# A change to a kernel

A Trainium2 kernel in raw Bass for eight cores. Each change is traced through the code before it is run; then its result is given, and at the end why.

## The inputs

From the reference program:

~~~python
kernel_name = 'mk_xattn_ffn_d4_seqx_r8_2d1d85'
~~~

The reference program's inputs, by name, type and shape, before any split over the cores:

~~~text
x: float32 [16, 64, 512]
ctx_4096: float32 [16, 64, 512]
mask_BxSxS2_ff0: float32 [16, 64, 64]
mask_1x1xSxS2_ff0: float32 [1, 1, 64, 64]
L0_xattn_Wq_w: float32 [512, 512]
L0_xattn_Wq_b: float32 [512]
L0_xattn_Wk_w: float32 [512, 512]
L0_xattn_Wk_b: float32 [512]
L0_xattn_fn_w: float32 [512]
L0_xattn_qn_w: float32 [512]
L0_xattn_kn_w: float32 [512]
L0_ffn_base_W: float32 [512, 512]
L0_ffn_gate_W: float32 [28, 512]
L0_ffn_lora_A: float32 [28, 8, 512]
L0_ffn_lora_B: float32 [28, 512, 8]
L1_xattn_wq: float32 [512, 4096]
L1_xattn_wk: float32 [512, 1024]
L1_xattn_wv: float32 [512, 1024]
L1_xattn_wo: float32 [4096, 512]
L1_ffn_weight_packed: int32 [8192, 16]
L1_ffn_weight_scale: float16 [8192, 1]
L1_ffn_weight_var_mask: bool [8192]
L1_ffn_bias: float32 [512]
L2_xattn_Wq: float32 [4096, 512]
L2_xattn_Wk: float32 [1024, 512]
L2_xattn_Wv: float32 [1024, 512]
L2_xattn_Wo: float32 [512, 4096]
L2_xattn_q_norm_w: float32 [128]
L2_xattn_k_norm_w: float32 [128]
L2_ffn_router_w: float32 [4, 512]
L2_ffn_A: float32 [4, 16, 512]
L2_ffn_B: float32 [4, 512, 16]
L3_xattn_Wq: float32 [512, 4096]
L3_xattn_Wk: float32 [512, 512]
L3_xattn_Wv: float32 [512, 512]
L3_xattn_Wo: float32 [4096, 512]
L3_ffn_W_base: float32 [512, 512]
L3_ffn_b_base: float32 [512]
L3_ffn_A_w: float32 [16, 512]
L3_ffn_B_w: float32 [512, 16]
L3_ffn_router_w: float32 [8, 512]
L3_ffn_cores: float32 [8, 16, 16]
~~~

## The kernel

This version passes the check below. Parts that the changes do not touch are left out, as marked.

~~~python
from contextlib import ExitStack
import concourse.bass as bass
import numpy as np
from concourse import mybir
F32 = mybir.dt.float32
F32R = mybir.dt.float32r
F16 = mybir.dt.float16
I32 = mybir.dt.int32
U32 = mybir.dt.uint32
U8 = mybir.dt.uint8
ALU = mybir.AluOpType
ACT = mybir.ActivationFunctionType
AX_X = mybir.AxisListType.X
P = 128
CORES = 8
B, S, D = 16, 64, 512
BPC = B // CORES
KC = D // P
HD = 128
HEADS = 32
GH = 4
GROUPS = HEADS // GH
NEG = -1.0e30
NKV = 8 * HD
C_BLK, C_COS, C_SIN, C_IOTA, C_END = 0, 128, 256, 384, 416
LAYERS = ("L1", "L2", "L3")
LAG_Q, LAG_S, LAG_P, LAG_O = 1, 2, 3, 4
STEPS = GROUPS + LAG_O
class Ffn:
    def __init__(self, name, phase, base, bias, experts, rank, mix, scale):
        self.name, self.phase, self.base, self.bias, self.experts, self.rank = name, phase, base, bias, experts, rank
        self.mix, self.scale = mix, scale
        self.wide = experts * rank
        self.chunks = 2 if self.wide > P else 1
        self.chunk = self.wide // self.chunks if self.chunks > 1 else P
        self.down = (rank if mix else self.wide) + experts
F0 = Ffn("F0", 1, True, False, 28, 8, False, 2.0)
F1 = Ffn("F1", 3, True, True, 0, 0, False, 1.0)
F2 = Ffn("F2", 5, False, False, 4, 16, False, 4.0)
F3 = Ffn("F3", 7, True, True, 8, 16, True, 2.0)
FFNS = {f.name: f for f in (F0, F1, F2, F3)}
VALUE_STEPS = (1, 2)
def layer_blocks(lay):
    out = []
    for i in range(STEPS):
        if i < GROUPS:
            out.append((lay, "q", i))
        if lay == "L2" and i in VALUE_STEPS:
            out.append(("L2", "v", VALUE_STEPS.index(i)))
        if 0 <= i - LAG_O:
            out.append((lay, "o", i - LAG_O))
    return out
STREAM = [("L0", "k"), ("L0", "q"), ("L1", "k", 0), ("L1", "k", 1), ("L1", "v", 0), ("F0", "base"), ("L1", "v", 1)] + layer_blocks("L1")
STREAM += [("L2", "k", 0), ("F1", "base"), ("L2", "k", 1)] + layer_blocks("L2")
STREAM += [("L3", "k", "ctx"), ("L3", "v", "ctx")] + layer_blocks("L3") + [("F3", "base")]
def weight_of(block):
    return block[:2] if block[2:] in (("ctx",), ("x",)) else block
WEIGHTS = list(dict.fromkeys(weight_of(b_) for b_ in STREAM if b_[0] != "F1"))
F1_BLOCK = STREAM.index(("F1", "base"))
RING, HIGH = 10, 4
ROWS_IN = 6
PLAIN_QUERIES = {"L0": 1, "L1": 4, "L2": 4, "L3": 1}
SPLIT_OUTPUTS = {"L1": (), "L2": (4, 5, 6), "L3": (4, 5, 6, 7)}
def native(block):
    if block[1] == "q":
        return len(block) == 2 or block[2] < PLAIN_QUERIES[block[0]]
    if block[1] == "o":
        return block[2] not in SPLIT_OUTPUTS[block[0]]
    return block[1] == "base" or block[0] in ("L0", "L1")
SPLITTED = [b_ for b_ in STREAM if not native(b_)]
SPLIT_AT = {("L1", i_): ("L1", "q", i_ + 2) for i_ in range(2, 6)}
SPLIT_AT.update({("L2", i_): ("L2", "q", i_ + 4) for i_ in range(4)})
SPLIT_AT.update({("L2", i_): ("L2", "o", i_) for i_ in (4, 5, 6)})
SPLIT_AT.update({("L3", i_): ("L3", "q", i_ + 3) for i_ in range(1, 5)})
SPLIT_AT.update({("L3", i_): ("L3", "o", i_ - 1) for i_ in (5, 6, 7, 8)})
SPLIT_AT.update({("L1", 8): ("L2", "k", 0), ("L1", 9): ("L2", "k", 1), ("L1", 10): ("L2", "v", 0), ("L2", 8): ("L3", "k", "ctx"), ("L2", 9): ("L3", "v", "ctx")})
BLOCK = KC * D
VALUES = [("L2", "v", 0), ("L2", "v", 1)]
DENSE = [b_ for b_ in STREAM if b_[1] in ("k", "q", "v") and b_ not in VALUES]
X_BLOCKS = [("L3", "k", "x"), ("L3", "v", "x")]
DENSE[DENSE.index(("L3", "q", 1)):DENSE.index(("L3", "q", 1))] = X_BLOCKS
GATES = ["F0", "F2", "F3"]
for f_, before_ in (("F0", ("L1", "v", 0)), ("F2", ("L3", "k", "ctx")), ("F3", ("L3", "q", GROUPS - 1))):
    DENSE.insert(DENSE.index(before_) + 1, (f_, "gate"))
SPLIT_PHASES = [2, 4, 6]
TURNS = [("x", 0), ("L0", "k"), ("L0", "q"), ("x", 1), ("L1", "k", 0), ("x", 2), ("L1", "k", 1)]
TURNS += [("L1", "q", g_) for g_ in range(GROUPS)]
TURNS += [("x", 3), ("L2", "k", 0), ("x", 4), ("L2", "k", 1)] + [("L2", "q", g_) for g_ in range(GROUPS)]
TURNS += [("x", 5), ("L3", "k", "ctx"), ("x", 6), ("L3", "q", 0), ("L3", "k", "x")] + [("L3", "q", g_) for g_ in range(1, GROUPS)] + [("x", 7)]
NORMED = [d_ for d_ in DENSE if d_[0] == "L2" and d_[1] in "kq"]
ROWS = [t_ for t_ in TURNS if t_[0] in ("L0", "L1", "L2", "L3")]
ROTATED = [t_ for t_ in ROWS if t_[0] == "L1"]
POOL_ADDS = [("L1", "k", 1)] + [("L1", "q", g_) for g_ in range(LAG_O, GROUPS)]
GROUP_USES = {lay_: [(lay_, g_) for g_ in range(GROUPS)] for lay_ in LAYERS}
SCORES = ["L0"] + GROUP_USES["L1"] + GROUP_USES["L2"] + GROUP_USES["L3"] + ["F3"]
PTURNS = ["L0", "F0"] + GROUP_USES["L1"] + GROUP_USES["L2"] + ["F2"] + GROUP_USES["L3"] + ["F3"]
OUTS = GROUP_USES["L1"] + GROUP_USES["L2"] + GROUP_USES["L3"]
SPLIT_OUTS = [u_ for u_ in OUTS if u_[1] in SPLIT_OUTPUTS[u_[0]]]
SUMS = ["L0", "F0", "L1", "F1", "L2", "F2", "L3", "F3"]
def build(nc, a, out):
    with ExitStack() as ctx:
        def sb(name, cols, dt=F32):
            return ctx.enter_context(nc.sbuf_tensor(name, [P, cols], dt))
        def sem(name):
            return ctx.enter_context(nc.semaphore(name))
        o_banks = ctx.enter_context(nc.psum_tensor("o_banks", [P, 2 * 512], F32))
        bank = [ctx.enter_context(nc.psum_tensor(f"bank{i}", [P, 512], F32)) for i in range(6)]
        dense_bank, turn_bank, score_bank, pt_bank, sum_bank = bank[0:2], bank[2], bank[3], bank[4], bank[5]
        o_by_batch = o_banks[:, :].rearrange("p (b f) -> p b f", b=BPC)[:, :, 0:256]
# ... lines 110 to 113 left out
        for i in range(RING):
            with nc.sbuf_tensor(f"w_ring{i}", [P, BLOCK], F32) as loaded_block:
                ring.append(loaded_block)
            low.append(sb(f"w_low{i}", BLOCK, F32R))
        high = [sb(f"w_high{i}", BLOCK, F32R) for i in range(HIGH)]
        l0_rows = sb("l0_rows", 2 * D)
        c_nat, feat = l0_rows[:, 0:D], l0_rows[:, D:2 * D]
        x32 = c_nat
        gate_w = sb("gate_w", KC * F0.down)
        identity, cst = sb("identity", P), sb("cst", C_END)
        bias_rows = {"F1": sb("bias_F1", D), "F3": sb("bias_F3", D)}
        row_in = bias_rows["F1"][0:ROWS_IN, :]
        cT32 = sb("cT32", KC * P)[:, :].rearrange("p (c r) -> p c r", c=KC)
        m1, m2 = sb("m1", 4 * S), sb("m2", 4 * S)
        with nc.sbuf_tensor("up_F0", [P, 2 * D], F32) as up_f0:
            up = {"F0": up_f0}
        oT_lo = [sb(f"oT_lo{i}", GH * P, F32R)[:, :].rearrange("p (h r) -> p h r", h=GH) for i in range(2)]
        up.update({"F2": sb("up_F2", D), "F3": sb("up_F3", D)})
        cores = sb("cores", P)
        rows = [sb(f"rows{i}", D) for i in range(2)]
        rope_a, rope_b = sb("rope_a", D), sb("rope_b", D)
        squares, bk_row = rope_b, rope_a[:, :]
        kT = [sb(f"kT{i}", NKV) for i in range(2)]
        v = [sb(f"v{i}", NKV) for i in range(2)]
        qT = [sb(f"qT{i}", GH * P) for i in range(2)]
        s_sb = sb("s_sb", 512)
        probs = [sb(f"probs{i}", 512) for i in range(2)]
        pT = [sb(f"pT{i}", 512) for i in range(2)]
        xT32 = probs[0][:, :].rearrange("p (c r) -> p c r", c=KC)
        oT, oT_hi = [], []
        for i in range(2):
            with nc.sbuf_tensor(f"oT{i}", [P, GH * P], F32) as whole_output:
                oT.append(whole_output[:, :].rearrange("p (h r) -> p h r", h=GH))
            oT_hi.append(sb(f"oT_hi{i}", GH * P, F32R)[:, :].rearrange("p (h r) -> p h r", h=GH))
        hm = sb("hm", 2 * P)
        mT = sb("mT", P)
        packed, scale16, mask_words = sb("packed", 2 * D, I32), sb("scale16", 2 * D, F16), sb("mask_words", D // 2, I32)
        nib, scales = up["F0"][:, :].bitcast(I32), l0_rows[:, :]
        mask8 = mask_words[:, :].bitcast(U8)
        small = sb("small", 192)
        idx8 = sb("idx8", 8, U32)
        ident = identity[:, :]
        blk = cst[:, C_BLK:C_BLK + P]
        iota = cst[:, C_IOTA:C_IOTA + 32]
        stats, mv, rstd = small[:, 0:6], small[:, 6:8], small[:, 8:9]
        mx, sm, rc = small[:, 12:16], small[:, 16:20], small[:, 20:24]
        ss, rn = small[:, 24:28], small[:, 28:32]
        feat_ss, feat_r = small[:, 32:33], small[:, 33:34]
        ss0 = {"q": small[:, 34:35], "k": small[:, 35:36]}
        r0 = {"q": small[:, 36:37], "k": small[:, 37:38]}
        eps5, eps6, eps_q = small[:, 9:10], small[:, 10:11], small[:, 11:12]
        qk_w = small[:, 48:52]
        lg, top8, idxf = small[:, 56:88], small[:, 88:96], small[:, 96:98]
        gate_d, gate_e, gate_a, gate_r = [small[:, 98 + i:99 + i] for i in range(4)]
        norm_w, tables = small[:, 162:163], small[:, 164:188]
        fn_t, _, _, qn_t, kn_t, norms = [tables.rearrange("p (c r) -> p r c", r=ROWS_IN)[:, i, :] for i in range(ROWS_IN)]
        gates, gates2 = small[:, 104:132], small[:, 132:160]
        s_x, s_ctx, s_ident, s_cst, s_rows = sem("x_loaded"), sem("ctx_loaded"), sem("ident_loaded"), sem("cst_loaded"), sem("rows_loaded")
        s_up0, s_f1, s_up, s_gate = sem("up_F0_loaded"), sem("f1_loaded"), sem("up_loaded"), sem("gate_loaded")
        s_mask, s_bias = sem("masks_loaded"), [sem("bias_F1_loaded"), sem("bias_F3_loaded")]
        s_out = sem("out_stored")
        loaded = [sem(f"loaded{i}") for i in range(RING)]
        f1_ready = sem("f1_ready")
        w_hi, w_lo = sem("w_hi"), sem("w_lo")
        dense_full, dense_free = sem("dense_full"), [sem(f"dense_free{i}") for i in range(2)]
        rows_ready, turn_full, turn_free = sem("rows_ready"), sem("turn_full"), sem("turn_free")
        ctx_turned, ctx_plain, ctx_hi, ctx_lo, feat_turned = sem("ctx_turned"), sem("ctx_plain"), sem("ctx_hi"), sem("ctx_lo"), sem("feat_turned")
        tables_full, tables_ready = sem("tables_full"), sem("tables_ready")
        rows_spread, bk_copied, k_biased = sem("rows_spread"), sem("bk_copied"), sem("l0_k_biased")
        xn_ready, x_added, sum_full = sem("xn_ready"), sem("x_added"), sem("sum_full")
        s_full, s_free, s_shift, s_exp = sem("scores_full"), sem("scores_free"), sem("scores_shifted"), sem("scores_exp")
# ... lines 185 to 195 left out
        def nth(uses, use):
            return uses.index(use) + 1
        def slot_loads(n):
            return len([m for m in range(n + 1) if m % RING == n % RING and m != F1_BLOCK])
        def at(*block_):
            return STREAM.index(block_)
        def summed(name):
            if name in LAYERS:
                return wo_done, nth(OUTS, (name, GROUPS - 1))
            return sum_full, nth([u for u in SUMS if u not in LAYERS], name)
        def used(n):
            block_ = STREAM[n]
            if block_[2:] == ("ctx",):
                block_ = block_[:2] + ("x",)
            if block_[1] == "o":
                return wo_done, nth(OUTS, (block_[0], block_[2]))
            if block_[1] == "base":
                return summed(block_[0])
            if block_ in VALUES:
                return v_full, nth(VALUES, block_)
            return dense_full, nth(DENSE, block_)
        HALVES = [slice(0, BLOCK // 2), slice(BLOCK // 2, BLOCK)]
        def high_area(n):
            return high[SPLITTED.index(STREAM[n]) % HIGH][:, :]
        def low_area(n):
            return low[n % RING][:, :]
        def by_chunk(area):
            return area.rearrange("p (c n) -> p c n", c=KC)
        def heads(ap):
            return ap.rearrange("p (h d) -> p h d", h=GH)
        def turned(ap):
            return ap.rearrange("p (c r) -> p c r", r=P)
        x_banks = (turn_bank, pt_bank)
        def l3_rows(of):
            return [(b if of == "x" else 1 - b, slice(b * S, (b + 1) * S)) for b in range(BPC)]
        def plain_x_ready(phase, j):
            return (turn_free, nth(TURNS, ("x", phase))) if j else (x_plain, phase + 1)
        spread = {"fn": o_banks[:, D:2 * D], "bk": sum_bank[:, :]}
        def split_in(lay, i):
            return [at(*SPLIT_AT[lay, i])] if (lay, i) in SPLIT_AT else []
        def last_group(lay):
            return lay, GROUPS - 1
        def phase_of(use):
            return SUMS.index(use if use in SUMS else use[0])
        def scored(use):
            return s_full, nth(SCORES, use)
        block = ctx.enter_context(nc.Block())
        @block.sync
        def _(sp):
            sp.dma_start(x[:, :], a["x"]).then_inc(s_x, 16)
            sp.dma_start(c_nat, a["ctx"]).then_inc(s_ctx, 16)
            for n, name in enumerate(STREAM):
                if name == ("L1", "k", 0):
                    sp.dma_start(cst[:, :], a["cst"]).then_inc(s_cst, 16)
                if name == ("F0", "base"):
                    sp.dma_start(gate_w[:, :], a["gF0"]).then_inc(s_gate, 16)
                if name == ("L1", "v", 1):
                    sp.dma_start(up["F0"][0:F0.chunk, :], a["upF0"]).then_inc(s_up0, 16)
                if name == ("L1", "q", 2):
                    sp.dma_start(m1[:, :], a["m1"]).then_inc(s_mask, 16)
# ... lines 256 to 260 left out
                if name == ("L1", "o", 2):
                    sp.dma_start(up["F2"][:, :], a["upF2"]).then_inc(s_up, 16)
                    sp.dma_start(up["F3"][:, :], a["upF3"]).then_inc(s_up, 16)
                    sp.dma_start(cores[:, :], a["cores"]).then_inc(s_up, 16)
                if name in (("L1", "q", 7), ("L3", "q", 4)):
                    f = F2 if name[0] == "L1" else F3
                    sp.wait_ge(dense_full, nth(DENSE, ((F0 if f is F2 else F2).name, "gate")))
                    sp.dma_start(gate_w[:, 0:KC * f.down], a["g" + f.name]).then_inc(s_gate, 16)
                if name == ("L1", "o", 3):
# ... lines 270 to 296 left out
        def _(act):
            def high_half(n, j):
                m = SPLITTED.index(STREAM[n])
                if j == 0:
                    act.wait_ge(loaded[n % RING], 16 * slot_loads(n))
                if j == 0 and m >= HIGH:
                    act.wait_ge(*used(STREAM.index(SPLITTED[m - HIGH])))
                half = HALVES[j]
                nc.scalar.activation(high_area(n)[:, half], ring[n % RING][:, half], ACT.Copy).then_inc(w_hi, 1)
            def high_w(n):
                high_half(n, 0)
                high_half(n, 1)
            steps = [0]
            def chain(ins):
                steps[0] += 1
                ins.then_inc(act_step, 1)
                act.wait_ge(act_step, steps[0])
            def root(dst, src, scale, eps, done):
                chain(nc.scalar.activation(dst, src, ACT.Ln, scale=scale, bias=eps))
                nc.scalar.activation(dst, dst, ACT.Exp, scale=-0.5).then_inc(done, 1)
            def norm_x(phase):
                act.wait_ge(var_x, phase + 1)
                root(rstd, mv[:, 1:2], 1.0, eps5, root_x)
            def norm_heads(use):
                act.wait_ge(var_heads, nth(NORMED, use))
                root(rn, ss, 1.0 / HD, eps5, root_heads)
            def by_half(area, j):
                return area[:, j * 2:j * 2 + 2, :]
            def x_turned(phase, j):
                if j == 0:
                    act.wait_ge(x_half, phase + 1)
                else:
                    act.wait_ge(turn_full, nth(TURNS, ("x", phase)))
                return turned(x_banks[j][:, 0:2 * P])
            def high_x(phase):
                act.wait_ge(*plain_x_ready(phase, 1))
                nc.scalar.activation(xT[0], turned(x32), ACT.Copy).then_inc(x_hi, 1)
            def plain_x(phase):
                for j in range(2):
                    src = x_turned(phase, j)
                    dst = xT32 if phase == 0 else turned(x32)
                    nc.scalar.activation(by_half(dst, j), src, ACT.Copy).then_inc(turn_free if j else x_plain, 1)
            def copy_turned(use, dst, src, scale=1.0):
                act.wait_ge(turn_full, nth(TURNS, use))
                nc.scalar.activation(dst, src, ACT.Copy, scale=scale).then_inc(turn_free, 1)
            def turned_keys(lay, j):
                use = (lay, "k", j)
                src = heads(turn_bank[:, :])
                if lay != "L3":
                    if lay == "L2":
                        act.wait_ge(norm_ready, 1)
                    copy_turned(use, heads(kT[LAYERS.index(lay)][:, j * D:(j + 1) * D]), src, norm_w if lay == "L2" else 1.0)
                    return
                act.wait_ge(*scored(last_group("L1")))
                act.wait_ge(turn_full, nth(TURNS, use))
                dst = kT[0][:, :].rearrange("p (h b k) -> p h b k", h=4, b=BPC)
                for i, (b, place) in enumerate(l3_rows(j)):
                    ins = nc.scalar.activation(dst[:, :, b, place], src[:, :, i * S:(i + 1) * S], ACT.Copy, scale=float(HD) ** -0.5)
# ... lines 355 to 371 left out
            def square_heads(use):
                n = DENSE.index(use)
                act.wait_ge(dense_full, n + 1)
                act.wait_ge(rows_ready, ROWS.index(use))
                nc.scalar.activation(squares[:, :], dense_bank[n % 2][:, :], ACT.Square).then_inc(squared, 1)
            def exp_scores(use, width, scale, total=None):
                act.wait_ge(s_shift, nth(SCORES, use))
                sv = s_sb[:, 0:width]
                if use[0] == "L3":
                    for j in range(4):
                        part = slice(j * P, (j + 1) * P)
                        ins = nc.scalar.activation(s_sb[:, part], score_bank[:, part], ACT.Exp, bias=mx[:, j:j + 1], accum_out=sm[:, j:j + 1])
                    ins.then_inc(s_exp, 1)
                elif total is None:
                    nc.scalar.activation(sv, sv, ACT.Exp, scale=scale).then_inc(s_exp, 1)
                else:
                    nc.scalar.activation(sv, sv, ACT.Exp, scale=scale, accum_out=total).then_inc(s_exp, 1)
            def copy_probs(use, width=512, rows_=P, scale=1.0):
                n = PTURNS.index(use)
                act.wait_ge(pt_full, n + 1)
                if n >= 2 and PTURNS[n - 2] in OUTS:
                    act.wait_ge(o_full, nth(OUTS, PTURNS[n - 2]))
                elif n >= 2:
                    act.wait_ge(*summed(PTURNS[n - 2]))
                nc.scalar.activation(pT[n % 2][0:rows_, 0:width], pt_bank[0:rows_, 0:width], ACT.Copy, scale=scale).then_inc(pt_ready, 1)
            def copy_o(use):
                n = OUTS.index(use)
                act.wait_ge(o_full, n + 1)
                if n >= 2:
                    act.wait_ge(wo_done, n - 1)
                dst = (oT_hi if use in SPLIT_OUTS else oT)[n % 2].rearrange("p h (b r) -> p b h r", b=BPC)
                nc.scalar.activation(dst, o_by_batch.rearrange("p b (h r) -> p b h r", h=GH), ACT.Copy).then_inc(o_copied, 1)
# ... lines 404 to 420 left out
            def l0_rows_of(j):
                return rows[ROWS.index(("L0", j)) % 2][:, :]
# ... lines 423 to 441 left out
            def ffn(f, between=None):
                act.wait_ge(gate_in, ("F0", "F2", "F3").index(f.name) + 1)
                if f.mix:
                    nc.scalar.activation(gates[:, 0:f.experts], gates[:, 0:f.experts], ACT.Exp, accum_out=gate_a).then_inc(gate_out, 1)
                else:
                    nc.scalar.activation(gate_e, gate_d, ACT.Exp).then_inc(gate_out, 1)
                if between:
                    between()
                copy_probs(f.name, f.chunks * P, f.chunk, 1.0 if f.mix else f.scale)
                if f.mix:
                    act.wait_ge(s_full, nth(SCORES, f.name))
                    nc.scalar.activation(mT[:, :], score_bank[:, 0:P], ACT.Copy, scale=f.scale).then_inc(mx_ready, 1)
            def copy_queries(use):
                n = OUTS.index(use)
                if n >= 2:
                    act.wait_ge(*scored(OUTS[n - 2]))
                copy_turned((use[0], "q", use[1]), qT[n % 2][:, :].rearrange("p (b h r) -> p h b r", b=BPC, h=GH),
                            turn_bank[:, :].rearrange("p (h b r) -> p h b r", h=GH, b=BPC))
# ... lines 460 to 565 left out
        def _(dve):
            steps = [0]
            def mark(ins):
                steps[0] += 1
                ins.then_inc(dve_step, 1)
                return steps[0]
            def chain(ins):
                dve.wait_ge(dve_step, mark(ins))
            def low_w(n):
                m = SPLITTED.index(STREAM[n])
                dve.wait_ge(w_hi, 2 * m + 2)
                nc.vector.tensor_tensor(low_area(n), ring[n % RING][:, :], high_area(n).bitcast(F32), ALU.subtract).then_inc(w_lo, 1)
            def low_x(phase):
                dve.wait_ge(x_hi, SPLIT_PHASES.index(phase) + 1)
                nc.vector.tensor_tensor(xT[1], turned(x32), xT[0].bitcast(F32), ALU.subtract).then_inc(x_lo, 1)
            def layer_norm(phase, between=None):
                chain(nc.vector.bn_stats(stats, x[:, :]))
                nc.vector.bn_aggr(mv, stats).then_inc(var_x, 1)
                if between:
                    between()
                dve.wait_ge(root_x, phase + 1)
                if phase >= 1:
                    dve.wait_ge(turn_full, nth(TURNS, ("x", phase - 1)))
                nc.vector.tensor_scalar(xn[:, :], x[:, :], mv[:, 0:1], rstd, ALU.subtract, ALU.mult).then_inc(xn_ready, 1)
            def add_sum(name, biases=0):
                if biases:
                    dve.wait_ge(bias_added, biases)
                dve.wait_ge(*summed(name))
                nc.vector.tensor_tensor(x[:, :], sum_bank[:, :], x[:, :], ALU.add).then_inc(x_added, 1)
                dve.wait_ge(x_added, nth(SUMS, name))
            def rows_of(use):
                n = ROWS.index(use)
                if n >= 1:
                    dve.wait_ge(rows_ready, n)
                if n >= 2:
                    dve.wait_ge(turn_full, nth(TURNS, ROWS[n - 2]))
                return rows[n % 2][:, :]
# ... lines 603 to 619 left out
            def norm_heads(use):
                n = DENSE.index(use)
                dst = rows_of(use)
                dve.wait_ge(squared, 3 + nth(NORMED, use))
                nc.vector.tensor_reduce(ss, heads(squares[:, :]), AX_X, ALU.add).then_inc(var_heads, 1)
                dve.wait_ge(root_heads, nth(NORMED, use))
                nc.vector.tensor_tensor(heads(dst), heads(dense_bank[n % 2][:, :]), rn.unsqueeze(2).to_broadcast([P, GH, HD]), ALU.mult)\
                    .then_inc(rows_ready, 1)
                dve.wait_ge(rows_ready, nth(ROWS, use))
                dve.sem_inc(dense_free[n % 2], 1)
            def copy_rows(use):
                n = DENSE.index(use)
                dst = rows_of(use)
                dve.wait_ge(dense_full, n + 1)
                nc.vector.tensor_copy(dst, dense_bank[n % 2][:, :]).then_inc(rows_ready, 1)
                dve.wait_ge(rows_ready, nth(ROWS, use))
                dve.sem_inc(dense_free[n % 2], 1)
            def take_rows(use):
                {"L1": rope, "L2": norm_heads, "L3": copy_rows}[use[0]](use)
            def gates_top2(f, bank_):
                e, w = f.experts, f.wide
                if e < 8:
                    chain(nc.vector.memset(lg[:, e:8], -3.0e38))
# ... lines 643 to 650 left out
                first = mark(nc.vector.tensor_scalar(gates[:, 0:e], iota[:, 0:e], idxf[:, 0:1], None, ALU.is_equal))
                dve.wait_ge(gate_out, 1 + ("F0", "F2").index(f.name))
                total = mark(nc.vector.tensor_scalar(gate_a, gate_e, 1.0, None, ALU.add))
                second = mark(nc.vector.tensor_scalar(gates2[:, 0:e], iota[:, 0:e], idxf[:, 1:2], gate_e, ALU.is_equal, ALU.mult))
# ... lines 655 to 659 left out
            def gates_all(f, bank_):
                e, r = f.experts, f.rank
                chain(nc.vector.tensor_reduce(gate_d, bank_[:, r:r + e], AX_X, ALU.max))
                nc.vector.tensor_scalar(gates[:, 0:e], bank_[:, r:r + e], gate_d, None, ALU.subtract).then_inc(gate_in, 1)
                dve.wait_ge(gate_out, 3)
                chain(nc.vector.reciprocal(gate_r, gate_a))
                return bank_[:, 0:r].unsqueeze(1).to_broadcast([P, e, r])
            def middle(f):
                n = DENSE.index((f.name, "gate"))
                dve.wait_ge(dense_full, n + 1)
                dve.wait_ge(zeroed, 1)
                h = (gates_all if f.mix else gates_top2)(f, dense_bank[n % 2])
                e = f.experts
                nc.vector.scalar_tensor_tensor(out=hm[:, 0:f.wide].rearrange("p (e r) -> p e r", e=e), in0=h, scalar=gate_r,
                                               in1=gates[:, 0:e].unsqueeze(2).to_broadcast([P, e, f.rank]),
                                               op0=ALU.mult, op1=ALU.mult).then_inc(p_ready, 1)
                dve.wait_ge(p_ready, nth(PTURNS, f.name))
                dve.sem_inc(dense_free[n % 2], 1)
            def f1_nibbles(part):
                if part:
                    chain(nc.vector.tensor_scalar(packed[:, :], packed[:, :], 15, None, ALU.bitwise_and))
                else:
                    chain(nc.vector.tensor_scalar(nib, packed[:, :], 4, 15, ALU.logical_shift_right, ALU.bitwise_and))
            def f1_scales(part):
                if part:
                    chain(nc.vector.tensor_tensor(scales, scale16[:, :], scales, ALU.mult))
                else:
                    dve.wait_ge(s_f1, 3 * 16)
                    chain(nc.vector.tensor_scalar(scales, mask8, 0.5, 0.5, ALU.mult, ALU.add))
            def f1_weight(half):
                dve.wait_ge(*used(F1_BLOCK - RING))
                dst = ring[F1_BLOCK % RING][:, HALVES[half]].rearrange("p (s n) -> p s n", s=2)
                of_half = slice(half * D, (half + 1) * D)
                for part, src in enumerate((packed[:, :], nib)):
                    nc.vector.scalar_tensor_tensor(out=dst[:, part, :], in0=src[:, of_half], scalar=-8.0, in1=scales[:, of_half],
                                                   op0=ALU.add, op1=ALU.mult).then_inc(f1_ready, 1)
            dve.wait_ge(s_x, 16)
# ... lines 697 to 737 left out
            def attend(lay):
                wide = lay == "L3"
                w = P if wide else S
                sv = s_sb[:, 0:4 * w].rearrange("p (j k) -> p j k", j=4)
                def shift_scores(use):
                    dve.wait_ge(p_ready, PTURNS.index(use))
                    dve.wait_ge(s_full, nth(SCORES, use))
                    src = score_bank[:, 0:4 * w].rearrange("p (j k) -> p j k", j=4)
                    if not wide:
                        m = m1 if lay == "L1" else m2
                        nc.vector.scalar_tensor_tensor(out=s_sb[:, 0:4 * w], in0=score_bank[:, 0:4 * w], scalar=float(HD) ** -0.5, in1=m[:, :],
                                                       op0=ALU.mult, op1=ALU.add).then_inc(s_free, 1)
                        dve.wait_ge(s_free, nth(SCORES, use))
                        src = sv
                    if wide:
                        nc.vector.tensor_reduce(mx, src, AX_X, ALU.max, negate=True).then_inc(s_shift, 1)
                        return
                    chain(nc.vector.tensor_reduce(mx, src, AX_X, ALU.max))
                    nc.vector.tensor_tensor(sv, src, mx.unsqueeze(2).to_broadcast([P, 4, w]), ALU.subtract).then_inc(s_shift, 1)
                def low_o(use):
                    n = OUTS.index(use)
                    dve.wait_ge(o_copied, n + 1)
                    hi, lo = [o[n % 2].rearrange("p h (b r) -> p b h r", b=BPC) for o in (oT_hi, oT_lo)]
                    nc.vector.tensor_tensor(lo, o_by_batch.rearrange("p b (h r) -> p b h r", h=GH), hi.bitcast(F32), ALU.subtract).then_inc(o_lo, 1)
                def probabilities(use):
                    dve.wait_ge(s_exp, nth(SCORES, use))
                    if not wide:
                        chain(nc.vector.tensor_reduce(sm, sv, AX_X, ALU.add))
                    chain(nc.vector.reciprocal(rc, sm))
                    n = OUTS.index(use)
                    if n >= 2:
                        dve.wait_ge(pt_full, nth(PTURNS, OUTS[n - 2]))
                    dst = probs[n % 2][:, 0:4 * w].rearrange("p (j k) -> p j k", j=4)
                    nc.vector.tensor_tensor(dst, sv, rc.unsqueeze(2).to_broadcast([P, 4, w]), ALU.mult).then_inc(p_ready, 1)
                for i in range(STEPS):
                    lead = i < (LAG_O if lay == "L2" else 2)
                    if lay != "L1" and LAG_O <= i:
                        if LAG_O < i < GROUPS:
                            for n in split_in(lay, i - 1):
                                low_w(n)
                        if i <= GROUPS:
                            shift_scores((lay, i - LAG_S))
                            if i < GROUPS:
                                take_rows((lay, "q", i))
                            probabilities((lay, i - LAG_S))
                        if i + 1 - LAG_O in SPLIT_OUTPUTS[lay]:
                            low_o((lay, i + 1 - LAG_O))
                        if i == GROUPS:
                            shift_scores((lay, i + 1 - LAG_S))
                            probabilities((lay, i + 1 - LAG_S))
                        if i >= GROUPS:
                            for n in split_in(lay, i - 1):
                                low_w(n)
                        continue
                    if 0 <= i - LAG_S < GROUPS and not (lay == "L2" and i < LAG_O):
                        shift_scores((lay, i - LAG_S))
                    if wide and i == 0:
                        low_x(6)
                    if i < GROUPS:
                        take_rows((lay, "q", i))
                    if i == 1 and not wide:
                        low_x({"L1": 2, "L2": 4}[lay])
                    if lead and lay == "L1" or wide and i == 1:
                        for n in split_in(lay, i):
                            low_w(n)
                    if wide and i == 0:
                        low_w(at("L3", "q", 1))
                        take_rows(("L3", "k", "x"))
                        low_w(at("L3", "q", 2))
                        n = DENSE.index(("L3", "v", "x"))
                        dve.wait_ge(dense_full, n + 1)
                        for b, place in l3_rows("x"):
                            ins = nc.vector.tensor_copy(v[0][place, b * D:(b + 1) * D], dense_bank[n % 2][place, :])
                        ins.then_inc(dense_free[n % 2], 1)
                        low_w(at("L3", "q", 3))
                    if 0 <= i - LAG_S < GROUPS:
                        probabilities((lay, i - LAG_S))
                    if lay == "L1" and LAG_S <= i < GROUPS or wide and LAG_S <= i < LAG_O:
                        for n in split_in(lay, i):
                            low_w(n)
                    if lead and lay == "L2":
                        if LAG_S - 1 <= i < LAG_O - 1:
                            shift_scores((lay, i + 1 - LAG_S))
                        for n in split_in(lay, i):
                            low_w(n)
                    if lay == "L1" and i in (8, 9):
                        f1_weight(i - 8)
                    if i >= GROUPS:
                        for n in split_in(lay, i):
                            low_w(n)
                    if lay == "L1" and i in (4, 5):
                        f1_scales(i - 4)
                    if lay == "L1" and i in (6, 7):
                        f1_nibbles(i - 6)
            middle(F0)
            add_sum("F0")
            layer_norm(2)
            dve.wait_ge(s_mask, 2 * 16)
            attend("L1")
            add_sum("L1")
            layer_norm(3)
            take_rows(("L2", "k", 0))
            add_sum("F1", 1)
            layer_norm(4)
            take_rows(("L2", "k", 1))
            low_w(at("L2", "v", 1))
            attend("L2")
            add_sum("L2")
            layer_norm(5)
            take_rows(("L3", "k", "ctx"))
            middle(F2)
            add_sum("F2")
            layer_norm(6)
            attend("L3")
            add_sum("L3")
            layer_norm(7)
            middle(F3)
            add_sum("F3", 2)
        @block.tensor
        def _(pe):
            def stream(dst, n, lhs, first, last, high=None, low=None, between={}):
                whi, wlo = by_chunk(high_area(n)), by_chunk(low_area(n))
                m = SPLITTED.index(STREAM[n])
                def high_low():
                    for c in range(KC):
                        if c == 0:
                            pe.wait_ge(w_lo, m + 1)
                        yield nc.tensor.matmul(dst, lhs(c)[0], wlo[:, c, :], start=False, stop=last and not low and c == KC - 1)
                def low_high():
                    for c in range(KC):
                        if low:
                            low(c)
                        yield nc.tensor.matmul(dst, lhs(c)[1], whi[:, c, :], start=False, stop=last and bool(low) and c == KC - 1)
                for c in range(KC):
                    if c % 2 == 0:
                        pe.wait_ge(w_hi, 2 * m + c // 2 + 1)
                    if high:
                        high(c)
                    nc.tensor.matmul(dst, lhs(c)[0], whi[:, c, :], start=first and c == 0, stop=False)
                def both():
                    yield from high_low() if low else low_high()
                    yield from low_high() if low else high_low()
# ... lines 880 to 883 left out
            def stream_raw(dst, n, lhs, first, last, between={}, ready=None):
                w = by_chunk(ring[n % RING][:, :])
                pe.wait_ge(*((f1_ready, 4) if n == F1_BLOCK else (loaded[n % RING], 16 * slot_loads(n))))
                for c in range(KC):
                    if ready:
                        ready(c)
                    ins = nc.tensor.matmul(dst, lhs(c), w[:, c, :], start=first and c == 0, stop=last and c == KC - 1)
                    if c in between:
                        between[c]()
                return ins
            def high_of(phase):
                return lambda c: c == 0 and pe.wait_ge(x_hi, SPLIT_PHASES.index(phase) + 1)
            def low_of(phase):
                return lambda c: c == 0 and pe.wait_ge(x_lo, SPLIT_PHASES.index(phase) + 1)
            def x_rows(c):
                return [p[:, c, :] for p in xT]
            def ctx_rows(c):
                return [p[:, c, :] for p in cT]
            def plain_of(phase):
                def wait(c):
                    if c % 2 == 0:
                        pe.wait_ge(*plain_x_ready(phase, c // 2))
                return wait
            def bank_free(use):
                n = DENSE.index(use)
                if n >= 2:
                    pe.wait_ge(dense_free[n % 2], (n - 2) // 2 + 1)
                return dense_bank[n % 2][:, :]
            def dense_ctx(use, between={}):
                stream_raw(bank_free(use), at(*use), lambda c: cT32[:, c, :], True, True, between).then_inc(dense_full, 1)
            def dense_x(use, phase, between={}):
                stream_raw(bank_free(use), at(*use), lambda c: x32[:, c * P:(c + 1) * P], True, True, between, plain_of(phase)).then_inc(dense_full, 1)
            def dense(use, lhs, phase=None, between={}):
                n = DENSE.index(use)
                w = at(*(use[:2] + ("ctx",) if use in X_BLOCKS else use))
                bank_free(use)
                waits = (high_of(phase), low_of(phase)) if phase is not None else (None, None)
                stream(dense_bank[n % 2][:, :], w, lhs, True, True, *waits, between).then_inc(dense_full, 1)
            def values_ctx(j):
                if j == 0:
                    pe.wait_ge(o_copied, nth(OUTS, last_group("L1")))
                stream(o_banks[:, j * D:(j + 1) * D], at(*VALUES[j]), ctx_rows, True, True).then_inc(v_full, 1)
            def gate(f):
                n = DENSE.index((f.name, "gate"))
                pe.wait_ge(s_gate, 16 * nth(GATES, f.name))
                pe.wait_ge(dense_free[n % 2], (n - 2) // 2 + 1)
                for c in range(KC):
                    plain_of(f.phase)(c)
                    ins = nc.tensor.matmul(dense_bank[n % 2][:, 0:f.down], x32[:, c * P:(c + 1) * P], gate_w[:, c * f.down:(c + 1) * f.down],
                                           start=c == 0, stop=c == KC - 1)
                ins.then_inc(dense_full, 1)
# ... lines 935 to 950 left out
            def turn_ctx():
                for c in range(KC):
                    ins = nc.tensor.transpose(o_banks[:, c * P:(c + 1) * P], c_nat[:, c * P:(c + 1) * P], ident)
                ins.then_inc(ctx_turned, 1)
            def spread_row(i, dst, stop=True):
                return nc.tensor.matmul(dst, ident[0:ROWS_IN, i:i + 1].to_broadcast([ROWS_IN, P]), row_in, start=True, stop=stop)
            def turn_tables():
                for c in range(KC):
                    ins = nc.tensor.transpose(score_bank[:, c * ROWS_IN:(c + 1) * ROWS_IN], row_in[:, c * P:(c + 1) * P], ident[0:ROWS_IN, 0:ROWS_IN])
                ins.then_inc(tables_full, 1)
            def turn_x(phase):
                if phase:
                    pe.wait_ge(pt_ready, max([0] + [nth(PTURNS, u) for u in PTURNS if phase_of(u) < phase]))
                pe.wait_ge(xn_ready, phase + 1)
                turn(("x", phase), xn[:, :], phase == F1.phase)
            def turn_rows(use):
                pe.wait_ge(rows_ready, nth(ROWS, use))
                turn(use, rows[ROWS.index(use) % 2][:, :])
            def base(f, last, between={}):
                return stream_raw(sum_bank[:, :], at(f.name, "base"), lambda c: x32[:, c * P:(c + 1) * P], True, last, between, plain_of(f.phase))
            def turn_middle(f):
                n = PTURNS.index(f.name)
                pe.wait_ge(p_ready, n + 1)
                pe.wait_ge(pt_ready, n)
                for c in range(f.chunks):
                    ins = nc.tensor.transpose(pt_bank[0:f.chunk, c * P:(c + 1) * P], hm[:, c * f.chunk:(c + 1) * f.chunk], ident)
                ins.then_inc(pt_full, 1)
            def mix(f):
                n = PTURNS.index(f.name)
                pe.wait_ge(s_up, 3 * 16)
                pe.wait_ge(pt_ready, n + 1)
                nc.tensor.matmul(score_bank[:, 0:P], cores[:, :], pT[n % 2][:, 0:P], start=True, stop=True).then_inc(s_full, 1)
            def experts_up(f):
                n = PTURNS.index(f.name)
                pe.wait_ge(*((s_up0, 16) if f is F0 else (s_up, 3 * 16)))
                pe.wait_ge(pt_ready, n + 1)
                if f.mix:
                    pe.wait_ge(mx_ready, 1)
                mid = mT if f.mix else pT[n % 2]
                for c in range(f.chunks):
                    ins = nc.tensor.matmul(sum_bank[:, :], mid[0:f.chunk, c * P:(c + 1) * P], up[f.name][0:f.chunk, c * D:(c + 1) * D],
                                           start=not f.base and c == 0, stop=c == f.chunks - 1)
                ins.then_inc(sum_full, 1)
            def keep_clock(times):
                for _ in range(times):
                    nc.tensor.matmul(score_bank[:, :], cT[0][:, 0, :], cT[0].rearrange("p c r -> p (c r)"), start=True, stop=True)
# ... lines 997 to 1005 left out
            pe.wait_ge(feat_turned, 1)
            stream_raw(k_bank, at("L0", "k"), lambda c: oT[0][:, c, :], True, True).then_inc(dense_full, 1)
            spread_row(2, q_bank, False).then_inc(rows_spread, 1)
            stream_raw(q_bank, at("L0", "q"), lambda c: xT32[:, c, :], False, True, ready=plain_of(0)).then_inc(dense_full, 1)
            turn_rows(("L0", "k"))
            pe.wait_ge(ctx_plain, 1)
            def scores_l0():
                pe.wait_ge(turn_free, nth(TURNS, ("L0", "q")))
                for c in range(KC):
                    ins = nc.tensor.matmul(score_bank[:, 0:P], qT[0][:, c * P:(c + 1) * P], qT[1][:, c * P:(c + 1) * P],
                                           start=c == 0, stop=c == KC - 1)
                ins.then_inc(s_full, 1)
            dense_ctx(("L1", "k", 0), {0: lambda: turn_rows(("L0", "q")), 2: scores_l0})
            def turn_l0():
                pe.wait_ge(p_ready, 1)
                nc.tensor.transpose(pt_bank[:, 0:P], s_sb[:, 0:P], ident).then_inc(pt_full, 1)
            def attended_l0():
                pe.wait_ge(pt_ready, 1)
                pe.wait_ge(feat_ready, 1)
                nc.tensor.matmul(sum_bank[:, :], pT[0][:, 0:P], feat, start=True, stop=True).then_inc(sum_full, 1)
            dense_ctx(("L1", "k", 1), {1: turn_l0, 2: attended_l0})
            dense_ctx(("L1", "v", 0), {2: lambda: turn_x(1)})
            gate(F0)
            turn_rows(("L1", "k", 0))
            pe.wait_ge(x_added, 1)
            base(F0, False, {2: lambda: turn_middle(F0)})
            experts_up(F0)
            dense_ctx(("L1", "v", 1))
            turn_x(2)
            pe.wait_ge(ctx_lo, 1)
            def attend(lay):
                wide = lay == "L3"
                w = P if wide else S
                phase = {"L1": 2, "L2": 4, "L3": 6}[lay]
                for i in range(STEPS):
                    def scores(g):
                        use = (lay, g)
                        keys = "x" if wide else 0 if g < GROUPS // 2 else 1
                        pe.wait_ge(turn_free, max(nth(TURNS, u) for u in ((lay, "q", g), (lay, "k", keys))))
                        q = qT[OUTS.index(use) % 2]
                        if wide:
                            pe.wait_ge(s_exp, SCORES.index(use))
                            for j in range(4):
                                at = (g // 2) * 2 * P + (j // 2) * P
                                for h in range(2):
                                    ins_ = nc.tensor.matmul(score_bank[h * S:(h + 1) * S, j * P:(j + 1) * P], q[:, j * P + h * S:j * P + (h + 1) * S],
                                                           kT[0][:, at:at + P], start=True, stop=True)
                            ins_.then_inc(s_full, 1)
                        else:
                            pe.wait_ge(s_free, SCORES.index(use))
                            for j in range(4):
                                b = 1 - j % 2
                                at, of_q = g * P + (1 - b) * S, b * 256 + (j // 2) * P
                                for h in range(2):
                                    ins_ = nc.tensor.matmul(score_bank[h * S:(h + 1) * S, j * S:(j + 1) * S], q[:, of_q + h * S:of_q + (h + 1) * S],
                                                           kT[LAYERS.index(lay)][:, at:at + S], start=True, stop=True)
                            ins_.then_inc(s_full, 1)
                    def output(g):
# ... lines 1064 to 1071 left out
                        for b in range(BPC):
                            keys = slice(0, P) if wide else slice((1 - b) * S, (2 - b) * S)
                            of_b = v[0][:, b * D + (g // 2) * HD:][:, 0:HD] if wide else v[LAYERS.index(lay)][keys, g * HD:(g + 1) * HD]
                            ins_ = nc.tensor.matmul(o_by_batch[:, b, :], of_b, p_[keys, b * 256:(b + 1) * 256] if wide else p_[keys, 0:256],
                                                    start=True, stop=True)
                        ins_.then_inc(o_full, 1)
                    def turn_probs(g):
                        n = PTURNS.index((lay, g))
                        slot = OUTS.index((lay, g)) % 2
                        pe.wait_ge(p_ready, n + 1)
                        pe.wait_ge(pt_ready, n)
                        for j in range(4 if wide else 2):
                            ins_ = nc.tensor.transpose(pt_bank[:, j * P:(j + 1) * P], probs[slot][:, j * P:(j + 1) * P], ident)
                        ins_.then_inc(pt_full, 1)
# ... lines 1086 to 1116 left out
                        def next_parts():
                            output(g + 1)
                            if i < GROUPS + LAG_S - 1:
                                scores(i + 1 - LAG_S)
# ... lines 1121 to 1157 left out
def kernel(**inputs):
# ... lines 1159 to 1161 left out
    def by_input(m):
        return m.reshape(KC, P, m.shape[1]).transpose(1, 0, 2).reshape(P, KC * m.shape[1])
    def pad(m, n):
        out = np.zeros((n,) + m.shape[1:], m.dtype)
        out[:m.shape[0]] = m
        return out
# ... lines 1168 to 1177 left out
    for lay, (q, o, k, v) in by_layer.items():
# ... lines 1179 to 1190 left out
    cst[:, C_COS:C_COS + HD] = np.tile(np.concatenate([np.cos(ang), np.cos(ang)], axis=1), (BPC, 1))
    cst[:, C_SIN:C_SIN + HD] = np.tile(np.concatenate([-np.sin(ang), np.sin(ang)], axis=1), (BPC, 1))
# ... lines 1193 to 1199 left out
    shared = {
# ... lines 1201 to 1207 left out
        "m2": np.tile(m2, (2, 4)),
# ... lines 1209 to 1219 left out
    for core in range(CORES):
        own = slice(core * BPC, (core + 1) * BPC)
        m1 = np.tile(f["mask_BxSxS2_ff0"][own][::-1].transpose(1, 0, 2).reshape(S, BPC * S), (2, 2))
# ... lines 1223 to 1226 left out
    aps = {k: nc.dram_tensor(f"in_{k}", v.shape, mybir.dt.from_np(v.dtype), kind="ExternalInput").ap() for k, v in maps[0].items()}
    out = nc.dram_tensor("out_x", (P, D), F32, kind="ExternalOutput").ap()
# ... lines 1229 to 1232 left out
~~~

## The check

Each version is built for the chip and then run in the instruction-level simulator with its race detector on. The run must end, and the outputs must be finite and agree with the reference within bounds. A version can fail by a data race, a semaphore race, a deadlock, NaN or inf, wrong values, a read of memory that it has not written, or a refusal by the build. The simulator fills memory that was never written with NaN and refuses most reads of bytes that still belong to an earlier tile.

## Change 1, to the kernel above

~~~diff
--- before.py
+++ after.py
@@ -60,7 +60,7 @@
 RING, HIGH = 10, 4
 ROWS_IN = 6
 PLAIN_QUERIES = {"L0": 1, "L1": 4, "L2": 4, "L3": 1}
-SPLIT_OUTPUTS = {"L1": (), "L2": (4, 5, 6), "L3": (4, 5, 6, 7)}
+SPLIT_OUTPUTS = {"L1": (4, 5, 6), "L2": (4, 5, 6), "L3": (4, 5, 6, 7)}
 def native(block):
     if block[1] == "q":
         return len(block) == 2 or block[2] < PLAIN_QUERIES[block[0]]
@@ -73,7 +73,8 @@
 SPLIT_AT.update({("L2", i_): ("L2", "o", i_) for i_ in (4, 5, 6)})
 SPLIT_AT.update({("L3", i_): ("L3", "q", i_ + 3) for i_ in range(1, 5)})
 SPLIT_AT.update({("L3", i_): ("L3", "o", i_ - 1) for i_ in (5, 6, 7, 8)})
-SPLIT_AT.update({("L1", 8): ("L2", "k", 0), ("L1", 9): ("L2", "k", 1), ("L1", 10): ("L2", "v", 0), ("L2", 8): ("L3", "k", "ctx"), ("L2", 9): ("L3", "v", "ctx")})
+SPLIT_AT.update({("L1", g_ + 2): ("L1", "o", g_) for g_ in (4, 5, 6)})
+SPLIT_AT.update({("L1", 9): ("L2", "k", 0), ("L1", 10): ("L2", "k", 1), ("L1", 11): ("L2", "v", 0), ("L2", 8): ("L3", "k", "ctx"), ("L2", 9): ("L3", "v", "ctx")})
 BLOCK = KC * D
 VALUES = [("L2", "v", 0), ("L2", "v", 1)]
 DENSE = [b_ for b_ in STREAM if b_[1] in ("k", "q", "v") and b_ not in VALUES]
@@ -810,9 +811,11 @@
                             ins = nc.vector.tensor_copy(v[0][place, b * D:(b + 1) * D], dense_bank[n % 2][place, :])
                         ins.then_inc(dense_free[n % 2], 1)
                         low_w(at("L3", "q", 3))
+                    if lay == "L1" and i == GROUPS:
+                        low_w(at("L1", "o", 5))
                     if 0 <= i - LAG_S < GROUPS:
                         probabilities((lay, i - LAG_S))
-                    if lay == "L1" and LAG_S <= i < GROUPS or wide and LAG_S <= i < LAG_O:
+                    if lay == "L1" and LAG_S <= i < GROUPS - 1 or wide and LAG_S <= i < LAG_O:
                         for n in split_in(lay, i):
                             low_w(n)
                     if lead and lay == "L2":
@@ -822,13 +825,15 @@
                             low_w(n)
                     if lay == "L1" and i in (8, 9):
                         f1_weight(i - 8)
-                    if i >= GROUPS:
+                        low_o((lay, i + 1 - LAG_O))
                         for n in split_in(lay, i):
                             low_w(n)
                     if lay == "L1" and i in (4, 5):
                         f1_scales(i - 4)
                     if lay == "L1" and i in (6, 7):
                         f1_nibbles(i - 6)
+                    if lay == "L1" and i == GROUPS - 1:
+                        low_o((lay, 4))
             middle(F0)
             add_sum("F0")
             layer_norm(2)
@@ -836,9 +841,11 @@
             attend("L1")
             add_sum("L1")
             layer_norm(3)
+            low_w(at("L2", "k", 1))
             take_rows(("L2", "k", 0))
             add_sum("F1", 1)
             layer_norm(4)
+            low_w(at("L2", "v", 0))
             take_rows(("L2", "k", 1))
             low_w(at("L2", "v", 1))
             attend("L2")
~~~

### Trace

1. The hunks, in order.
   - `SPLIT_OUTPUTS["L1"]` becomes (4, 5, 6). This touches `native`, `SPLITTED`, `SPLIT_OUTS`, and `oT_hi`/`oT_lo` in L1.
   - `SPLIT_AT` gains L1 steps 6, 7, 8 for o4, o5, o6. L2 k0, k1 and v0 move to steps 9, 10, 11.
   - In the DVE's `attend`, `low_w(at("L1","o",5))` is added at i = 8.
   - The L1 `low_w` range shrinks to i = 2..6.
   - The `if i >= GROUPS:` line goes. A `low_o` and the `split_in` loop now sit under `if lay == "L1" and i in (8, 9):`.
   - `low_o((lay, 4))` is added at the end of i = 7.
   - After `attend("L1")`, `low_w` of L2 k1 follows `layer_norm(3)`, and `low_w` of L2 v0 follows `layer_norm(4)`.

2. Does the order of `low_w` still match `SPLITTED`? PE waits `w_lo, m + 1`, so the calls must follow m.
   - Stream order of split blocks: L1 q4, q5, q6, q7 (m = 0..3), o4 (4), o5 (5), o6 (6), L2 k0 (7), k1 (8), v0 (9), v1 (10).
   - DVE order: i = 2..5 gives q4..q7, and i = 6 gives o4. At i = 7 the range has ended. i = 8 gives o5 from the new line, then o6 from `split_in`. i = 9 gives k0. After `attend` come k1, v0 and v1.
   - The sequences agree. L2 and L3 leave by `continue` from i = 4 on, so the lost `i >= GROUPS` line served only L1. At i = 10 and 11 the moved calls after `attend` replace it.

3. Can the high areas block? `high_half` with m >= 4 waits on `used(SPLITTED[m - HIGH])`.
   - o4, o5, o6 and k0 wait for q4, q5, q6 and q7.
   - k1, v0 and v1 wait for `wo_done` of o4, o5 and o6.
   - Each wait points back in the stream. ACT's issue loop is left out, so its exact place for step 11 is not visible, and no cycle shows in the printed lines.

4. Does `low_o((L1, 4))` at i = 7 wait on something that needs a later DVE step?
   - It waits `o_copied` >= 5, which needs `output(4)`, which needs the probabilities of group 4.
   - `probabilities((lay, i - LAG_S))` ran for group 4 at i = 6 and group 5 at i = 7. Query rows through q7 were taken at i = 7.
   - L2 issues `low_o` of 4 at the same i = 7 after the same probabilities. The visible `next_parts` calls `output(g + 1)`. The rest of the PE loop and part of `output` are left out, so their waits on `o_lo` are not judged.
   - At i = 8, `f1_weight(0)` waits `used(F1_BLOCK - RING)`. Counting back from F1: k0, o7, o6, o5, o4, o3, q7, o2, q6, o1. So it waits for o1, `wo_done` >= 2, which is long past. No stall follows from the printed lines.

5. What memory does the new `low_o` write in L1? Its output is `oT_lo[n % 2]`. The allocation reads:
   - `with nc.sbuf_tensor("up_F0", [P, 2 * D], F32) as up_f0:` closes after `up = {"F0": up_f0}`.
   - Then `oT_lo = [sb(f"oT_lo{i}", GH * P, F32R)... for i in range(2)]`.

   `up_F0` is released before `oT_lo` is taken. It is 1024 fp32 columns, 4096 bytes a partition. The two `oT_lo` are 512 columns each, 2048 bytes each, and together exactly fill it. The ring uses the same idiom: `w_ring` closes and `w_low` follows at equal size, for an in-place subtract. So `oT_lo[0]` is `up_F0` columns 0..511 and `oT_lo[1]` is columns 512..1023.

6. Who else uses those bytes in L1? `nib, scales = up["F0"][:, :].bitcast(I32), l0_rows[:, :]`. `nib` is the whole 1024 columns of `up_F0`.
   - Written at i = 6 by `f1_nibbles(0)`: `nib` = `packed` >> 4 & 15.
   - At i = 7, `f1_nibbles(1)` masks `packed` in place; `nib` is not rewritten.
   - Read at i = 8 by `f1_weight(0)`, columns 0..511, and at i = 9 by `f1_weight(1)`, columns 512..1023, through `src[:, of_half]`.

   Before the change, `SPLIT_OUTPUTS["L1"]` was empty and no `low_o` ran in L1, so `nib` lived untouched from i = 6 to i = 9.

7. By hand through the change.
   - End of i = 7: `low_o((L1, 4))`, `OUTS.index` = 4, slot 0. It writes fp32r residuals over `nib` columns 0..511.
   - i = 8: `shift_scores` of group 6, `low_w` o5, probabilities, then `f1_weight(0)` reads `nib` 0..511, now residual bit patterns taken as int32. Next `low_o((L1, 5))`, n = 5, slot 1, writes columns 512..1023.
   - i = 9: `f1_weight(1)` reads columns 512..1023, also overwritten. `low_o((L1, 6))` then writes slot 0.

   Could swapped slots help? If `oT_lo[0]` lay in the upper half, the i = 7 write would spoil what `f1_weight(1)` reads at i = 9. Either placement loses nibbles, and no line recomputes `nib` in between.

8. What follows numerically? A small nonzero residual's bits read as int32 are around 1e9 in size, or negative for a negative float, instead of 0..15. `(src - 8) * scales` goes into `ring[F1_BLOCK % RING]`, and `base` of F1 streams it into `sum_bank`, which `add_sum("F1", 1)` adds to x. The values are huge but far inside the fp32 range, and the variance is near the square of that, still finite. The following `layer_norm(4)` rescales its output while x itself stays huge. NaN or inf is therefore not expected.

9. Would the race detector stop first? The overwrite and the read are both on the DVE. The Trainium skill says DVE is strict FIFO but that a same-engine read after a write needs a semaphore.
   - Between `low_o(4)` and `f1_weight(0)` stand the `s_free` wait in `shift_scores` and the `chain` calls of `probabilities`, all waits on later DVE instructions.
   - Between `low_o(5)` and `f1_weight(1)`, those of i = 9 stand likewise.

   The accesses are thus ordered, only in the wrong sense for the data. PE's reads of `oT_lo` meet only reads by `f1_weight`. `low_o(6)` waits on `o_copied`, and `copy_o` had waited `wo_done` >= 5, so PE is done with slot 0.

10. Are the bytes unwritten at the read? No: `low_o` has written every column of the slot, so this is no read of fresh NaN.

11. Weighing. The `low_w` order, high areas and visible waits hold. The overwrite of `nib` by `oT_lo` happens on every schedule, because both are in DVE program order. The forecast is finite but wrong F1 weights and an output outside the bounds. A race report is the lesser possibility.

Verdict before the run: it gives wrong values (chance of passing: 4 in 100).

### Result

The version read memory that it had not written, or went out of bounds.

~~~text
RuntimeError: Attempt to read data for sbuf tensor up_F0 (id: 45) accessed memory that's potentially conflicting with
  - oT_lo0 (line 104, 
~~~

## Trying a fix

Steps 5 to 7 found it: `nib` is the message's `up_F0`; `low_o((L1, 4))` writes `oT_lo0` over it before `f1_weight(0)` reads. The message is cut after line 104. The repair needs 1024 free columns from step 6 to 9; `kT[1]` is idle until L2's keys.

~~~diff
--- before.py
+++ after.py
@@ -150,5 +150,5 @@
         mT = sb("mT", P)
         packed, scale16, mask_words = sb("packed", 2 * D, I32), sb("scale16", 2 * D, F16), sb("mask_words", D // 2, I32)
-        nib, scales = up["F0"][:, :].bitcast(I32), l0_rows[:, :]
+        nib, scales = kT[1][:, :].bitcast(I32), l0_rows[:, :]
         mask8 = mask_words[:, :].bitcast(U8)
         small = sb("small", 192)
~~~

`kT[1]` has exactly 1024 fp32 columns, so no space is added. Its printed writer, `turned_keys("L2", j)`, waits for `turn_full`, which follows DVE rows issued after `f1_weight(1)`. `up_F0` is then read only by F0, before `add_sum("F0")`. The risks are a left-out use of `kT[1]`, and left-out ACT or PE waits around the new L1 split outputs, which the first fault may have hidden. Chance of passing: 80 in 100.

The patched version passed the check.

The run confirms that moving `nib` to `kT[1]` ends the refused read, and that no second fault which the check can see stood behind it; the patched version was not run on a chip. The patch cures the fault: the nibbles survive until `f1_weight` uses them. It adds no wait and keeps all of the change. It ties `kT[1]` to F1's nibbles from step 6 until `f1_weight(1)` at step 9, so L2's keys must be written after that. The risk from left-out lines, which the forecast named, did not show.

## Why change 1 failed

The deciding rule is the check's own: most reads of bytes that now belong to another tile are refused, whichever engine wrote them and however well the accesses are ordered. In the passing kernel `SPLIT_OUTPUTS["L1"]` was empty, so no `low_o` ran in L1 and `nib` survived. A chip would be harmed too: the same DVE order destroys the nibbles and yields wrong F1 weights, though this was not run.

The trace in hindsight. Steps 5 to 7 found the cause. Step 10 stopped short: "`low_o` has written every column of the slot, so this is no read of fresh NaN." It asked only whether the bytes had been written and assumed that settled the matter. The check's text also says that the simulator "refuses most reads of bytes that still belong to an earlier tile", and the failing read uses a name that no longer owns its bytes. Two names over one storage, as step 5 itself set out, should have sent the forecast to a refused read. Step 11 weighed only wrong values and a race report; wrong values are what the chip would be expected to show, but the simulator stops before any value is compared.

Step 9's sentence "PE's reads of `oT_lo` meet only reads by `f1_weight`" holds for the accesses through the name `nib`: nothing is written through that name after `low_o((lay, 4))`, and these reads of SBUF by PE and the DVE do not race with each other. Step 4's count back from F1 to o1 holds, and the patched version's pass agrees with steps 2 to 4 that the new order of `low_w` and `low_o` does not block.

To carry over. When a change starts using a buffer earlier in a kernel whose tensors reuse closed allocations, list every alias of those bytes and its last read; if a stale name is read after the new owner's write, this simulator refuses most such reads before wrong values can show.
